# A change to a kernel

A Trainium2 kernel in raw Bass. Each change is traced through the code before it is run; then its result is given, and at the end why.

## The inputs

The reference program's inputs, by name, type and shape:

~~~text
x: float32 [64, 32, 128]
itok_B_0_7: int32 [64]
itok_B_6_14: int32 [64]
L0_cond_Wi: float32 [8, 128, 512]
L0_cond_bi: float32 [8, 512]
L0_cond_Wo: float32 [8, 512, 128]
L0_cond_bo: float32 [8, 128]
L0_cond_gamma: float32 [8, 128]
L0_cond_beta: float32 [8, 128]
L1_cond_ln_g: float32 [128]
L1_cond_ln_b: float32 [128]
L1_cond_subj_emb: float32 [32, 64]
L1_cond_hyp_w1: float32 [64, 128]
L1_cond_hyp_b1: float32 [128]
L1_cond_hyp_w2: float32 [128, 128]
L1_cond_hyp_b2: float32 [128]
L1_cond_sty_w1: float32 [128, 64]
L1_cond_sty_b1: float32 [64]
L1_cond_sty_w2: float32 [64, 256]
L1_cond_sty_b2: float32 [256]
L1_cond_router_w: float32 [128, 8]
L1_cond_exp_w1: float32 [8, 128, 512]
L1_cond_exp_b1: float32 [8, 512]
L1_cond_exp_w2: float32 [8, 512, 128]
L1_cond_exp_b2: float32 [8, 128]
~~~

## The kernel

This version passes the check below. Parts that the changes do not touch are left out, as marked.

~~~python
from contextlib import ExitStack
import concourse.bass as bass
from concourse import mybir
F32 = mybir.dt.float32
I32 = mybir.dt.int32
U32 = mybir.dt.uint32
ALU = mybir.AluOpType
ACT = mybir.ActivationFunctionType
AX = mybir.AxisListType
P = 128
class Chain:
    def __init__(self, engine, semaphore):
        self.engine, self.semaphore, self.count = engine, semaphore, 0
    def mark(self, instruction):
        self.count += 1
        instruction.then_inc(self.semaphore, 1)
    def link(self, instruction):
        self.mark(instruction)
        self.join()
    def join(self):
        self.engine.wait_ge(self.semaphore, self.count)
def build(nc, x, expert_of, subject_of, Wi, bi, Wo, bo, gamma, beta, ln_g, ln_b, subj_emb, hyp_w1, hyp_b1,
          hyp_w2, hyp_b2, sty_w1, sty_b1, sty_w2, sty_b2, router_w, exp_w1, exp_b1, exp_w2, exp_b2, out):
    NS, S, D = x.shape
    E, _, FF = Wi.shape
    NU, SE = subj_emb.shape
    SH, SH2 = sty_w1.shape
    N = NS * S
    FT = FF // P
    TT = N // P
    SPT = P // S
    C = 512
    NB = N // C
    SB = C // S
    TB = C // P
    K = 2
    assert D == P
    G = SPT
    NW = (NS - E) // G + E
    NW2 = (K * N - E) // P + E
    assert NW % 2 == 0 and G * S == P
    NPAIR = NW // 2
    NP = N + P
# ... lines 44 to 52 stand in the diff
    def windows_for(n):
# ... lines 54 to 62 left out
    with ExitStack() as ctx:
        def sb(name, shape, dt=F32):
            return ctx.enter_context(nc.sbuf_tensor(name, shape, dt))
        def sem(name):
            return ctx.enter_context(nc.semaphore(name))
        bank = [ctx.enter_context(nc.psum_tensor(f"bank{i}", [P, 512], F32)) for i in range(8)]
        iota_row = sb("iota_row", [P, P])
# ... lines 70 to 72 left out
        iota_part = sb("iota_part", [P, 1])
        iota_diag = sb("iota_diag", [P, P])
        ident = sb("ident", [P, P])
        tri = sb("tri", [P, P])
        ones = sb("ones", [P, P])
# ... lines 78 to 80 left out
        upto = sb("upto", [P, 2 * E, 2 * E])
# ... lines 82 to 84 left out
        half_diag = sb("half_diag", [NS, NS, 2])
# ... lines 86 to 97 stand in the diff
        ids_col = sb("ids_col", [P, 2], I32)
# ... lines 99 to 109 left out
        quarter = sb("quarter", [P, E])
# ... lines 111 to 132 left out
        half_loc = sb("half_loc", [P, 1])
# ... lines 134 to 157 left out
        sty = sb("sty", [NU, 2 * D])
# ... lines 159 to 169 stand in the diff
        y = sb("y", [P, NW, D])
# ... lines 171 to 188 left out
        chosen = sb("chosen", [P, 2, 1 + TB, E])
        slot_part = sb("slot_part", [P, TB, K, E])
        slot_f = sb("slot_f", [P, TB, K])
# ... lines 192 to 219 stand in the diff
            emb_mm emb_out style_mm style_out small_out sub_mm sub_out xt_mm xt_act xt_dve film_mm film_ready
# ... lines 221 to 227 stand in the diff
        x_landed = [sem(f"x_landed{i}") for i in range(2)]
# ... lines 229 to 238 stand in the diff
        def expert_at(engine, words, w):
            return engine.snap(words[w // 2] // FIELD ** (w % 2) % E * FF, min_val=0, max_val=(E - 1) * FF)
        def gain_at(engine, words, w):
# ... lines 242 to 252 stand in the diff
        def _(sp):
            sp.dma_start(ids_all[:], expert_of.partition_broadcast(P)).then_inc(s["ids"], 16)
# ... lines 255 to 259 left out
            def load_wo(e):
                sp.dma_start(wo_sb[:, e * FF:(e + 1) * FF].rearrange("p (t d) -> p t d", t=FT),
                             Wo[e].rearrange("(t p) d -> p t d", p=P)).then_inc(s["wo"], 16)
# ... lines 263 to 269 stand in the diff
                    sp.wait_ge(s["up_done"], q - RING + 1)
                sp.dma_start(win_w[:, q % RING, :], weights[bass.ds(e, 1), :, :].rearrange("o p f -> p (o f)"))\
                    .then_inc(ring_landed[q % RING], 16)
            def store_y(w):
                sp.wait_ge(s["y_ready"], w + 1)
                sp.dma_start(y_rows[w * P:(w + 1) * P, :], y[:, w, :]).then_inc(s["y_stored"], 16)
            sp.wait_ge(s["words_ready"], 1)
            words = []
            for w in range(NW):
                load_word(sp, words, w)
# ... lines 280 to 315 stand in the diff
                sp.dma_start(o_all[:, t, :], o_tokens[:, t, :]).then_inc(o_landed[i], 16)
# ... lines 317 to 323 left out
        def _(pool):
            own = Chain(pool, s["pool_own"])
            G_ = nc.gpsimd
            def count(dst, pattern, base=0, step=0):
                return G_.iota(dst, pattern=pattern, base=base, channel_multiplier=step,
                               allow_small_or_imprecise_dtypes=True)
# ... lines 330 to 352 left out
            G_.memset(minus_half[:], -0.5).then_inc(s["consts2"], 1)
            for dst, src in ((gamma_all[:], gamma), (beta_all[:], beta), (b2_all[:], exp_b2)):
                pool.dma_start(dst, src.rearrange("e d -> (e d)").partition_broadcast(P)).then_inc(s["gains"], 16)
            for dst, src in ((b1_r[:], exp_b1), (rw[:], router_w), (cols[:, LG:LG + 1], col(ln_g)),
# ... lines 357 to 365 stand in the diff
                G_.memset(pack_weight[:, :, k], float(E ** k)).then_inc(s["masks"], 1)
            own.link(G_.memset(chosen[:, 0, 0, :], 0.0))
            count(chosen[0:1, 0, 0, :], [[RS, E]]).then_inc(s["masks"], 1)
# ... lines 369 to 372 left out
            def root_time(b):
                pool.wait_ge(s["time_var"], b + 1)
                G_.tensor_tensor(root[:], root[:], minus_half[:], ALU.pow).then_inc(s["time_root"], 1)
# ... lines 376 to 417 stand in the diff
            V = nc.vector
            samples = lambda v: v.rearrange("p (a n) -> p a n", n=S)
# ... lines 420 to 424 left out
            V.tensor_scalar(tri[:], iota_diag[:], 0.0, None, ALU.is_gt).then_inc(s["dve_const"], 1)
# ... lines 426 to 435 left out
            own.link(V.tensor_reduce(number[:], same[:], AX.X, ALU.add))
# ... lines 437 to 443 stand in the diff
            own.link(V.tensor_scalar(rest_w, rest_s, 1.0, None, ALU.min))
# ... lines 445 to 490 left out
            def sort_x(i):
# ... lines 492 to 504 stand in the diff
                V.tensor_scalar(x_w[:, w, :], x_t[:, bass.ds(start, P)], bo_c[:, w:w + 1], None, ALU.add)\
# ... lines 506 to 510 left out
            def late_constants():
                V.tensor_tensor(cmat[:], ident[:], sample_mean[:], ALU.subtract).then_inc(s["dve_const"], 1)
                dve.wait_ge(s["params_late"], 4 * 16)
                V.tensor_scalar(cols[:, LBN:LBN + 1], cols[:, LB:LB + 1], -1.0 / S ** 0.5, None, ALU.mult)\
                    .then_inc(s["dve_const"], 1)
                dve.wait_ge(s["masks"], 15)
                own.link(V.tensor_tensor(pack_mat[:], ident[:, 0:40].rearrange("p (a b) -> p a b", b=8), pack_weight[:],
                                         ALU.mult))
                V.tensor_reduce(pack_col[:], pack_mat[:], AX.X, ALU.add).then_inc(s["dve_const"], 1)
# ... lines 520 to 531 stand in the diff
                V.scalar_tensor_tensor(y_index[:], half_loc[:], 2.0, iota_part[:], ALU.mult, ALU.add)\
# ... lines 533 to 569 left out
            def var_time(b):
                dve.wait_ge(s["time_squared"], b + 1)
                own.link(V.tensor_reduce(root[:], samples(squared[:]), AX.X, ALU.add))
                V.tensor_scalar(root[:], root[:], 1e-8, None, ALU.add).then_inc(s["time_var"], 1)
# ... lines 574 to 594 left out
                V.tensor_tensor(lead[:], top[:, :, 0], top[:, :, 1], ALU.subtract).then_inc(s["lead_ready"], 1)
# ... lines 596 to 600 left out
            def place_pairs(b):
                dve.wait_ge(s["rank_mm"], b + 1)
                rank = bank[7][:, 64:64 + TB * E].rearrange("p (t e) -> p t e", e=E)
                own.link(V.tensor_tensor(slot_part[:], hot[:], rank.unsqueeze(2).to_broadcast([P, TB, K, E]), ALU.mult))
                own.link(V.tensor_reduce(slot_f[:], slot_part[:], AX.X, ALU.add))
# ... lines 606 to 617 stand in the diff
            for p in range(NPAIR):
                norm1_moments(p)
                if p == 1:
                    number_rows()
# ... lines 622 to 694 stand in the diff
            for w in range(NW2):
                if w + 2 < NW2:
# ... lines 697 to 702 stand in the diff
                dve.wait_ge(o_landed[i], 16)
# ... lines 704 to 707 left out
        def _(act):
            A = nc.scalar
# ... lines 710 to 718 left out
            def sort_x(i):
                act.wait_ge(s["xt_mm"], i + 1)
                A.copy(x_t[:, 0:N].rearrange("p (n h j) -> p j h n", h=2, j=S // 2)[:, i * 4:(i + 1) * 4],
                       bank[i][:].rearrange("p (j h n) -> p j h n", j=4, h=2)).then_inc(s["xt_act"], 1)
            act.wait_ge(s["consts"], 6)
            A.activation(table_call[:], half_col[:], ACT.Exp).then_inc(s["act_own"], 1)
            act.wait_ge(s["style_params"], 6 * 16)
            act.wait_ge(s["emb_mm"], 1)
            A.copy(emb_t[:], bank[6][0:SE, 0:NU]).then_inc(s["emb_out"], 1)
# ... lines 728 to 734 stand in the diff
            act.wait_ge(s["act_own"], 2)
            A.activation(soft[:, 1, :], soft[:, 2, :], ACT.Exp, scale=-1.0).then_inc(s["act_own"], 1)
# ... lines 737 to 742 stand in the diff
            A.copy(bi_c[:], bank[5][:, 0:FT * NW].rearrange("p (a n) -> p a n", a=FT)).then_inc(s["small_out"], 1)
# ... lines 744 to 751 left out
            words = []
            def affine(w):
# ... lines 754 to 762 left out
            def square_time(b):
                act.wait_ge(s["affine"], whole[b])
                if b == 0:
                    act.wait_ge(s["dve_const"], 3)
                else:
                    act.wait_ge(s["time_var"], b)
                A.activation(squared[:], h0_t[:, b * C:(b + 1) * C], ACT.Square, bias=cols[:, LBN:LBN + 1], scale=S ** -0.5)\
                    .then_inc(s["time_squared"], 1)
            def copy_rows(b):
                act.wait_ge(s["h_turned"], b + 1)
                A.copy(rows[:, b, :, :, 0:D], bank[6][:].rearrange("p (t d) -> p t d", t=TB).unsqueeze(2)
                       .to_broadcast([P, TB, K, D])).then_inc(s["rows_done"], 1)
            def gates(b):
                act.wait_ge(s["lead_ready"], b + 1)
                A.activation(gate[:], lead[:], ACT.Tanh, scale=0.5).then_inc(s["act_own"], 1)
                act.wait_ge(s["act_own"], 5 + b)
                for k, sign in enumerate((0.5, -0.5)):
                    A.activation(rows[:, b, :, k, D + 1], gate[:], ACT.Identity, bias=half_col[:], scale=sign)\
                        .then_inc(s["rows_done"], 1)
            for w in range(NW):
                gelu(w)
                if w == 0:
                    act.wait_ge(s["sub_mm"], 1)
                    A.copy(sorted_subject[:], bank[6][0:NU, 64:64 + NS]).then_inc(s["sub_out"], 1)
                if w == 1:
# ... lines 788 to 813 stand in the diff
                act.wait_ge(s["up_done"], NW + w + 1)
# ... lines 815 to 826 stand in the diff
            T = nc.tensor
            mm = T.matmul
# ... lines 829 to 832 left out
            def sort_x(i):
                pe.wait_ge(x_landed[i // 2], 32)
                for j in range(4):
                    t = 4 * i + j
                    last = mm(bank[i][:, j * P:(j + 1) * P], x_s[:, t, :], perm2[:], start=True, stop=True)
                last.then_inc(s["xt_mm"], 1)
# ... lines 839 to 911 left out
            def turn_z(p):
# ... lines 913 to 918 left out
                for h in range(2):
                    last = mm(bank[5][:, h * P:(h + 1) * P], z[:, p % 2, h, :], cmat[:], start=True, stop=True)
                last.then_inc(s["z_turned"], 1)
            def route(b):
                pe.wait_ge(s["film_done"], b + 1)
                if b == 0:
                    pe.wait_ge(s["small_out"], 3)
                    pe.wait_ge(s["rows_numbered"], 2)
# ... lines 927 to 932 stand in the diff
                if b:
                    pe.wait_ge(s["rows_done"], 3 * (b - 1) + 1)
                for t in range(TB):
                    last = T.transpose(bank[6][:, t * P:(t + 1) * P], hf[:, t * P:(t + 1) * P], ident[:])
# ... lines 937 to 942 stand in the diff
                for t in range(1, TB):
# ... lines 944 to 993 stand in the diff
                load_word2(pe, words2, w)
                expert = expert2_at(pe, words2, w, FF)
                if w == 0:
# ... lines 997 to 1002 stand in the diff
                              w2_sb[:, bass.ds(expert, FF)][:, ft * D:(ft + 1) * D], start=(ft == 0), stop=(ft == FT - 1))
                last.then_inc(s["down2_done"], 1)
# ... lines 1005 to 1007 left out
            for w in range(NW2):
                if w + 2 < NW2:
# ... lines 1010 to 1015 stand in the diff
        'L1_cond_hyp_w2', 'L1_cond_hyp_b2', 'L1_cond_sty_w1', 'L1_cond_sty_b1', 'L1_cond_sty_w2', 'L1_cond_sty_b2',
        'L1_cond_router_w', 'L1_cond_exp_w1', 'L1_cond_exp_b1', 'L1_cond_exp_w2', 'L1_cond_exp_b2']
def kernel(**inputs):
# ... lines 1019 to 1024 left out
    for name in _INS:
        a = _np.ascontiguousarray(inputs[name])
        arrays[f"in_{name}_dram"] = a
        args.append(nc.dram_tensor(f"in_{name}_dram", a.shape, _mybir.dt.from_np(a.dtype), kind="ExternalInput").ap())
    args.append(nc.dram_tensor("out_0_dram", inputs["x"].shape, _mybir.dt.float32, kind="ExternalOutput").ap())
# ... lines 1030 to 1032 left out
~~~

## The check

Each version is built for the chip and then run in the instruction-level simulator with its race detector on. The run must end, and the outputs must be finite and agree with the reference within bounds. A version can fail by a data race, a semaphore race, a deadlock, NaN or inf, wrong values, a read of memory that it has not written, or a refusal by the build. The simulator fills memory that was never written with NaN and refuses most reads of bytes that still belong to an earlier tile. The race detector takes semaphore waits and drains, with what follows from them, as order. Queue order serves between TensorE's matmuls and transposes, except in the row-tile case below; on another engine it does not order a compute instruction's write after an earlier compute instruction's read, whatever the distance. It also counts as data races, when nothing orders them, two engines on one PSUM bank and 32-partition quadrant, reads included; two matmuls from different row tiles of one tiling mode into one bank and quadrant; and two Pool instructions in which different Q7 cores both read or both write the same 16 partitions, the cores being counted from each operand's start partition. A wait on an engine's compute instruction covers its earlier compute instructions. Most reads of SBUF or PSUM bytes last written under another tensor's name are refused, padding included.

## Change 1, to the kernel above

~~~diff
--- before.py
+++ after.py
@@ -44,9 +44,13 @@
     RS = 2 * N
     ROW = D + 2
     TRASH = 1 + K * N
+    whole2 = lambda blocks: -(-(K * blocks * C - E * (P - 1)) // P)
+    PHASES = (whole2(2), whole2(3) - whole2(2), NW2 - whole2(3))
+    PHASE_AT = (0, PHASES[0], PHASES[0] + PHASES[1], NW2)
+    assert PHASES == (9, 8, 22)
     pair_rows = nc.dram_tensor("pair_rows", [E * RS, ROW], F32, kind="Internal").ap()
     y_rows = nc.dram_tensor("y_rows", [NW * P, D], F32, kind="Internal").ap()
-    o_rows = nc.dram_tensor("o_rows", [TRASH + NW2 * P, D], F32, kind="Internal").ap()
+    o_rows = nc.dram_tensor("o_rows", [TRASH + (NW2 + E) * P, D], F32, kind="Internal").ap()
     TPP = N // P
     def col(v):
         return v.rearrange("(p o) -> p o", o=1)
@@ -86,12 +90,11 @@
         half_of = sb("half_of", [NS, P])
         minus_half = sb("minus_half", [P, SB])
         expert_base = sb("expert_base", [P, E])
-        step_rows = sb("step_rows", [P, TT])
         trash = sb("trash", [P, NW2])
         pack_weight = sb("pack_weight", [P, 5, 8])
         pack_mat = sb("pack_mat", [P, 5, 8])
         pack_col = sb("pack_col", [P, 5])
-        zeros = sb("zeros", [P, ROW])
+        filler = sb("filler", [P, E, ROW])
         table_call = sb("table_call", [P, 1])
         tick = sb("tick", [P, 1])
         ids_all = sb("ids_all", [P, NS], I32)
@@ -159,11 +162,12 @@
         soft = sb("soft", [NU, 3, D])
         film_a = sb("film_a", [P, NS])
         film_b = sb("film_b", [P, NS])
-        RING = 6
+        RING = 8
         wo_sb = sb("wo_sb", [P, E * FF])
         w2_sb = sb("w2_sb", [P, E * FF])
         win_w = sb("win_w", [P, RING, FF])
-        x_s = sb("x_s", [P, S // 2, D])
+        o_all = sb("o_all", [P, TPP, K * D])
+        x_s = o_all[:, 0:S // 4, :].rearrange("p t (h d) -> p (t h) d", h=2)
         x_t = sb("x_t", [P, NP])
         x_w = sb("x_w", [P, NW, P])
         hidden = sb("hidden", [P, 3, FF])
@@ -192,28 +196,35 @@
         slot = sb("slot", [P, NB, TB * K], I32)
         rows = sb("rows", [P, NB, TB, K, ROW])
         counts = sb("counts", [P, 2, E])
-        steps2 = sb("steps2", [P, E, TT])
+        quota = sb("quota", [P, E])
+        taken = sb("taken", [P, E])
         windows2 = sb("windows2", [P, E])
         upto2 = sb("upto2", [P, E, E])
-        counted = sb("counted", [P, E])
         last2 = sb("last2", [P, E])
+        first2 = sb("first2", [P, E])
+        left2 = sb("left2", [P, E])
         cmp2 = sb("cmp2", [P, E])
         expert2 = sb("expert2", [P, 1])
         hot2 = sb("hot2", [P, E])
         picked = sb("picked", [P, 2, E])
         base2 = sb("base2", [P, 2])
         part128 = sb("part128", [P, 1])
+        from2 = sb("from2", [P, 1])
+        most2 = sb("most2", [P, 1])
+        begin2 = sb("begin2", [P, 1])
+        skipped = sb("skipped", [P, 1])
         row2 = sb("row2", [P, 1])
-        tail_table = sb("tail_table", [1, E], I32)
+        kept = sb("kept", [P, PHASES[2]])
         row_table = sb("row_table", [1, NW2], I32)
-        expert_words = sb("expert_words", [1, 5], I32)
+        expert_words = sb("expert_words", [1, 3, 5], I32)
         pairs = sb("pairs", [P, 8, ROW])
         h_t = sb("h_t", [P, 3, P])
         biased = sb("biased", [P, 2, D])
-        is_pad = sb("is_pad", [P, NW2])
+        moved = sb("moved", [P, NW2])
+        half_loc2 = sb("half_loc2", [P, 2])
         dest = sb("dest", [P, NW2], I32)
-        weighted = sb("weighted", [P, 3, D])
-        o_all = sb("o_all", [P, TPP, K * D])
+        OUTS = 12
+        weighted = sb("weighted", [P, OUTS, D])
         y_all = sb("y_all", [P, TPP * D])
         names = """ids expert_id subject_id style_params style_late biases params_late wo gains shifts w2 bias2
             consts consts2 consts3 masks pool_own dve_own act_own dve_const perm_ready hot_ready words_ready loc_ready
@@ -221,7 +232,7 @@
             idx_mm idx_read loc_mm bias_mm bias_out y_index_ready x_w_ready b1_mm b1_out rows_numbered
             up_done gelu_done down_done var1 root1 r_read y_ready var2 root2 z_ready z_turned affine
             y_stored time_squared time_var time_root film_done logits_mm h_turned rows_done
-            lead_ready chosen_ready carried rank_mm slots_done counts_mm tails_ready tails_zeroed
+            lead_ready chosen_ready carried filler_ready rank_mm slots_done counts_mm counts_read filled
             win2_ready win2_mm win2_out
             pairs_turned h_t_ready relu_done down2_done weighted_ready y_all_landed summed out_stored"""
         s = {name: sem(name) for name in names.split()}
@@ -229,10 +240,11 @@
         ring_landed = [sem(f"ring_landed{i}") for i in range(RING)]
         scattered = [sem(f"scattered{i}") for i in range(NB)]
         pairs_landed = [sem(f"pairs_landed{i}") for i in range(8)]
-        o_stored = [sem(f"o_stored{i}") for i in range(3)]
+        o_stored = [sem(f"o_stored{i}") for i in range(OUTS)]
         o_landed = [sem(f"o_landed{i}") for i in range(4)]
         block = ctx.enter_context(nc.Block())
         FIELD = E * (NS + 1)
+        ROUND = 12582912.0
         def load_word(engine, words, w):
             if w % 2 == 0:
                 words.append(engine.value_load(win_words[0:1, w // 2:w // 2 + 1], min_val=0, max_val=FIELD * FIELD - 1))
@@ -242,11 +254,17 @@
             return engine.snap(words[w // 2] // FIELD ** (w % 2) % E * D, min_val=0, max_val=(E - 1) * D)
         def start_at(engine, words, w):
             return engine.snap(words[w // 2] // FIELD ** (w % 2) // E % (FIELD // E) * S, min_val=0, max_val=N)
+        def phase_of(w):
+            return next(h for h in range(3) if w < PHASE_AT[h + 1])
         def load_word2(engine, words, w):
-            if w % 8 == 0:
-                words.append(engine.value_load(expert_words[0:1, w // 8:w // 8 + 1], min_val=0, max_val=E ** 8 - 1))
+            h = phase_of(w)
+            i, k = divmod(w - PHASE_AT[h], 8)
+            if k == 0:
+                words[h, i] = engine.value_load(expert_words[0:1, h, i:i + 1], min_val=0, max_val=E ** 8 - 1)
         def expert2_at(engine, words, w, step):
-            return engine.snap(words[w // 8] // E ** (w % 8) % E * step, min_val=0, max_val=(E - 1) * step)
+            h = phase_of(w)
+            i, k = divmod(w - PHASE_AT[h], 8)
+            return engine.snap(words[h, i] // E ** k % E * step, min_val=0, max_val=(E - 1) * step)
         def ring_use(q):
             return ring_landed[q % RING], 16 * (q // RING + 1)
         @block.sync
@@ -263,7 +281,9 @@
             def load_w2(e):
                 sp.dma_start(w2_sb[:, e * FF:(e + 1) * FF].rearrange("p (t d) -> p t d", t=FT),
                              exp_w2[e].rearrange("(t p) d -> p t d", p=P)).then_inc(s["w2"], 16)
-            for e in range(6):
+            sp.wait_ge(s["style_params"], 6 * 16)
+            sp.wait_ge(s["style_late"], 3 * 16)
+            for e in range(E - 2):
                 load_wo(e)
             def load_in(q, e, weights):
                 if q >= RING:
@@ -280,36 +300,35 @@
                 e = sp.snap(words[w // 2] // FIELD ** (w % 2) % E, min_val=0, max_val=E - 1)
                 load_in(w, e, Wi)
                 if w < 2:
-                    load_wo(6 + w)
-                if w >= RING:
-                    store_y(w - RING)
-                if 4 <= w < 4 + E:
-                    load_w2(w - 4)
-            for w in range(NW - RING, NW):
+                    load_wo(E - 2 + w)
+                if w == 2:
+                    sp.wait_ge(s["filler_ready"], 1)
+                    sp.dma_start(pair_rows.rearrange("(e r) c -> r e c", e=E)[0:P], filler[:]).then_inc(s["filled"], 16)
+                if 6 <= w < 6 + E:
+                    load_w2(w - 6)
+                if w >= 12:
+                    store_y(w - 12)
+            for w in range(NW - 12, NW):
                 store_y(w)
-            sp.wait_ge(s["win2_out"], 2)
             def load_pairs(w, row):
-                sp.dma_start(pairs[:, w % 8, :], pair_rows[bass.ds(row, P), :]).then_inc(pairs_landed[w % 8], 16)
-            first_rows = []
-            for w in range(4):
-                row = sp.value_load(row_table[0:1, w:w + 1], min_val=0, max_val=E * RS - P)
-                first_rows.append(row)
-                load_in(NW + w, sp.snap(row // RS, min_val=0, max_val=E - 1), exp_w1)
-            sp.wait_ge(s["tails_zeroed"], 16 * E)
-            for b in range(NB):
-                sp.wait_ge(scattered[b], 16 * TB * K)
-            for w in range(NW2):
-                if w < 4:
-                    row = first_rows[w]
-                else:
-                    row = sp.value_load(row_table[0:1, w:w + 1], min_val=0, max_val=E * RS - P)
                 if w >= 8:
                     sp.wait_ge(s["weighted_ready"], w - 7)
-                load_pairs(w, row)
-                if w >= 4:
-                    load_in(NW + w, sp.snap(row // RS, min_val=0, max_val=E - 1), exp_w1)
-            for i in range(3):
-                sp.wait_ge(o_stored[i], 16 * len(range(i, NW2, 3)))
+                sp.dma_start(pairs[:, w % 8, :], pair_rows[bass.ds(row, P), :]).then_inc(pairs_landed[w % 8], 16)
+            def load_window(w):
+                row = sp.value_load(row_table[0:1, w:w + 1], min_val=0, max_val=E * RS - P)
+                load_in(NW + w, sp.snap(row // RS, min_val=0, max_val=E - 1), exp_w1)
+                return row
+            for h in range(3):
+                sp.wait_ge(s["win2_out"], h + 1)
+                ahead = {w: load_window(w) for w in range(PHASE_AT[h], PHASE_AT[h] + 4)}
+                for b in ((0, 1), (2,), (3,))[h]:
+                    sp.wait_ge(scattered[b], 16 * TB * K)
+                for w in range(PHASE_AT[h], PHASE_AT[h + 1]):
+                    load_pairs(w, ahead[w])
+                    if w + 4 < PHASE_AT[h + 1]:
+                        ahead[w + 4] = load_window(w + 4)
+            for i in range(OUTS):
+                sp.wait_ge(o_stored[i], 16 * len(range(i, NW2, OUTS)))
             o_tokens = o_rows[1:1 + K * N, :].rearrange("(p t k) d -> p t (k d)", p=P, k=K)
             for i in range(4):
                 t = slice(i * TPP // 4, (i + 1) * TPP // 4)
@@ -357,9 +376,10 @@
                              (cols[:, LB:LB + 1], col(ln_b))):
                 pool.dma_start(dst, src).then_inc(s["params_late"], 16)
             G_.memset(ones[:], 1.0).then_inc(s["masks"], 1)
-            G_.memset(zeros[:], 0.0).then_inc(s["masks"], 1)
+            own.link(G_.memset(filler[:], 0.0))
+            count(filler[:, :, D], [[P, E]], base=TRASH + NW2 * P, step=1).then_inc(s["filler_ready"], 1)
+            G_.memset(taken[:], ROUND).then_inc(s["masks"], 1)
             count(expert_base[:], [[RS, E]]).then_inc(s["masks"], 1)
-            count(step_rows[:], [[P, TT]]).then_inc(s["masks"], 1)
             count(trash[:], [[P, NW2]], base=TRASH, step=1).then_inc(s["masks"], 1)
             count(part128[:], [[1, 1]], step=P).then_inc(s["masks"], 1)
             for k in range(8):
@@ -376,42 +396,50 @@
             def scatter_pairs(b, i):
                 if i == 0:
                     pool.wait_ge(s["rows_numbered"], 2)
+                    pool.wait_ge(s["filled"], 16)
                     pool.wait_ge(s["slots_done"], b + 1)
                     pool.wait_ge(s["rows_done"], 3 * (b + 1))
                 t, k = divmod(i, K)
                 pool.indirect_dma_start(pair_rows, bass.IndirectOffsetOnAxis(slot[:, b, i:i + 1], 0),
                                         rows[:, b, t, k, :], None).then_inc(scattered[b], 16)
+            def store_out(w):
+                pool.wait_ge(s["weighted_ready"], w + 1)
+                pool.indirect_dma_start(o_rows, bass.IndirectOffsetOnAxis(dest[:, w:w + 1], 0),
+                                        weighted[:, w % OUTS, :], None).then_inc(o_stored[w % OUTS], 16)
             for p in range(NPAIR):
                 root_of(p, 1)
-                if p in (4, 6, 9):
-                    root_time((4, 6, 9).index(p))
-                if p in (7, 8, 10):
-                    scatter_pairs(0, {7: 0, 8: 2, 10: 6}[p])
+                if p in (3, 5, 8):
+                    root_time((3, 5, 8).index(p))
+                if p in (6, 7, 9):
+                    scatter_pairs(0, {6: 0, 7: 2, 9: 6}[p])
+                if p == 10:
+                    scatter_pairs(1, 0)
                 root_of(p, 2)
-                if p in (7, 9):
-                    scatter_pairs(0, {7: 1, 9: 5}[p])
-                if p == 8:
+                if p in (6, 8):
+                    scatter_pairs(0, {6: 1, 8: 5}[p])
+                if p == 7:
                     scatter_pairs(0, 3)
                     scatter_pairs(0, 4)
-            scatter_pairs(0, 7)
-            for i in range(3):
+                if p == 9:
+                    scatter_pairs(0, 7)
+            for i in range(1, 4):
                 scatter_pairs(1, i)
             root_time(3)
-            for i in range(3, TB * K):
+            for i in range(4, TB * K):
                 scatter_pairs(1, i)
             for b in (2, 3):
                 for i in range(TB * K):
                     scatter_pairs(b, i)
+            for w in range(PHASE_AT[2]):
+                store_out(w)
             pool.wait_ge(s["y_index_ready"], 1)
             pool.wait_ge(s["y_stored"], 16 * NW)
             pool.indirect_dma_start(y_all[:], None, y_rows.rearrange("(r t) d -> r (t d)", t=TPP),
                                     bass.IndirectOffsetOnAxis(y_index[:], 0)).then_inc(s["y_all_landed"], 16)
-            for w in range(NW2):
-                pool.wait_ge(s["weighted_ready"], w + 1)
-                pool.indirect_dma_start(o_rows, bass.IndirectOffsetOnAxis(dest[:, w:w + 1], 0),
-                                        weighted[:, w % 3, :], None).then_inc(o_stored[w % 3], 16)
-            for i in range(3):
-                pool.wait_ge(o_stored[i], 16 * len(range(i, NW2, 3)))
+            for w in range(PHASE_AT[2], NW2):
+                store_out(w)
+            for i in range(OUTS):
+                pool.wait_ge(o_stored[i], 16 * len(range(i, NW2, OUTS)))
         @block.vector
         def _(dve):
             own = Chain(dve, s["dve_own"])
@@ -437,7 +465,7 @@
             full_s, rest_s, full_w, rest_w = (groups[:, 4 + i, :] for i in range(4))
             own.mark(V.scalar_tensor_tensor(smaller[:], idf_all[:], idf_col[:, 0:1], smaller[:], ALU.is_equal, ALU.mult))
             own.link(V.tensor_scalar(quarter[:], number[:], 1.0 / G, -(G - 1) / (2.0 * G), ALU.mult, ALU.add))
-            own.link(V.tensor_scalar(full_w, quarter[:], 12582912.0, 12582912.0, ALU.add, ALU.subtract))
+            own.link(V.tensor_scalar(full_w, quarter[:], ROUND, ROUND, ALU.add, ALU.subtract))
             own.mark(V.tensor_scalar(full_s, full_w, float(G), None, ALU.mult))
             own.link(V.scalar_tensor_tensor(rest_s, full_w, -float(G), number[:], ALU.mult, ALU.add))
             own.mark(V.tensor_reduce(in_expert[:], smaller[:], AX.X, ALU.add))
@@ -492,13 +520,13 @@
                 dve.wait_ge(s["xt_mm"], i + 1)
                 V.tensor_copy(x_sorted[:, i * 4:(i + 1) * 4], bank[i][:].rearrange("p (j h n) -> p j h n", j=4, h=2))\
                     .then_inc(s["xt_dve"], 1)
+            words = []
+            for w in range(0, 6, 2):
+                load_word(dve, words, w)
             sort_x(1)
             dve.wait_ge(s["style_mm"], 4)
             dve.wait_ge(s["style_late"], 3 * 16)
             V.tensor_tensor(sty[:], bank[7][0:NU, 4 * NS:4 * NS + 2 * D], sb2[:], ALU.add).then_inc(s["style_out"], 1)
-            words = []
-            for w in range(0, NW, 2):
-                load_word(dve, words, w)
             sort_x(3)
             def add_out_bias(w):
                 start = start_at(dve, words, w)
@@ -520,12 +548,12 @@
             def number_rows():
                 dve.wait_ge(s["idx_mm"], 1)
                 own.mark(V.tensor_scalar(row_number[:], bank[7][:, 128:128 + TT], part_in_sample[:, 0:1], None, ALU.add))
-                own.mark(V.tensor_copy(base2[:], bank[7][:, 160:162]))
+                own.mark(V.tensor_copy(half_loc2[:], bank[7][:, 160:162]))
                 V.tensor_copy(b1_c[:], bank[7][:, 192:192 + FT * E].rearrange("p (f e) -> p e f", f=FT))\
                     .then_inc(s["b1_out"], 1)
                 own.join()
                 tiles = row_number[:].rearrange("p (b t) -> p b t", b=NB)
-                own.mark(V.tensor_tensor(half_loc[:], base2[:, 0:1], base2[:, 1:2], ALU.subtract))
+                own.mark(V.tensor_tensor(half_loc[:], half_loc2[:, 0:1], half_loc2[:, 1:2], ALU.subtract))
                 V.tensor_scalar(rows[:, :, :, 0, D], tiles, float(K), 1.0, ALU.mult, ALU.add).then_inc(s["rows_numbered"], 1)
                 V.tensor_scalar(rows[:, :, :, 1, D], tiles, float(K), 2.0, ALU.mult, ALU.add).then_inc(s["rows_numbered"], 1)
                 own.join()
@@ -606,12 +634,49 @@
                 V.tensor_copy(slot[:, b, :], slot_f[:].rearrange("p t k -> p (t k)")).then_inc(s["slots_done"], 1)
                 V.tensor_reduce(chosen[:, (b + 1) % 2, 0, :], chosen[:, b % 2].rearrange("p t e -> p e t"), AX.X, ALU.add)\
                     .then_inc(s["carried"], 1)
+            def plan(h):
+                last = h == 2
+                dve.wait_ge(s["counts_mm"], h + 1)
+                V.tensor_tensor(counts[:, 1, :], bank[7][:, 128:128 + E], expert_base[:], ALU.subtract)\
+                    .then_inc(s["counts_read"], 1)
+                dve.wait_ge(s["counts_read"], h + 1)
+                own.link(V.tensor_scalar(quota[:], counts[:, 1, :], 1.0 / P, (P - 1) / (2.0 * P) * (1 if last else -1),
+                                         ALU.mult, ALU.add))
+                own.link(V.scalar_tensor_tensor(windows2[:], quota[:], ROUND, taken[:], ALU.add, ALU.subtract))
+                own.link(V.tensor_tensor(upto2[:], upto[:, 0:E, 0:E], windows2[:].unsqueeze(1).to_broadcast([P, E, E]), ALU.mult))
+                own.link(V.tensor_reduce(last2[:], upto2[:], AX.X, ALU.add))
+                own.mark(V.tensor_tensor(first2[:], last2[:], windows2[:], ALU.subtract))
+                own.link(V.tensor_scalar(cmp2[:], last2[:], iota_part[:, 0:1], None, ALU.is_le))
+                own.mark(V.scalar_tensor_tensor(counts[:, 0, :], first2[:], ROUND, taken[:], ALU.add, ALU.subtract))
+                own.link(V.tensor_reduce(expert2[:], cmp2[:], AX.X, ALU.add))
+                own.link(V.tensor_scalar(expert2[:], expert2[:], float(E - 1), None, ALU.min))
+                own.link(V.tensor_scalar(hot2[:], iota_row[:, 0:E], expert2[:, 0:1], None, ALU.is_equal))
+                own.link(V.tensor_tensor(picked[:], counts[:], hot2[:].unsqueeze(1).to_broadcast([P, 2, E]), ALU.mult))
+                own.link(V.tensor_reduce(base2[:], picked[:], AX.X, ALU.add))
+                own.mark(V.scalar_tensor_tensor(from2[:], base2[:, 0:1], -float(P), part128[:], ALU.mult, ALU.add))
+                own.link(V.tensor_scalar(most2[:], base2[:, 1:2], float(P), 0.0, ALU.subtract, ALU.max))
+                own.link(V.tensor_tensor(begin2[:], from2[:], most2[:], ALU.min))
+                own.mark(V.tensor_tensor(skipped[:], from2[:], begin2[:], ALU.subtract))
+                V.scalar_tensor_tensor(row2[:], expert2[:], float(RS), begin2[:], ALU.mult, ALU.add).then_inc(s["win2_ready"], 1)
+            def keep_plan(h):
+                n, at = PHASES[h], PHASE_AT[h]
+                dve.wait_ge(s["win2_mm"], h + 1)
+                own.mark(V.tensor_copy(row_table[:, at:at + n], bank[7][0:1, 192:192 + n]))
+                if h == 2:
+                    own.mark(V.tensor_scalar(kept[:], bank[7][:, 256:256 + n], iota_part[:, 0:1], None, ALU.is_le))
+                V.tensor_copy(expert_words[:, h, :], bank[7][0:1, 160:165]).then_inc(s["win2_out"], 1)
+                if h < 2:
+                    own.link(V.tensor_scalar(left2[:], first2[:], float(n), -1.0, ALU.subtract, ALU.mult))
+                    own.link(V.scalar_tensor_tensor(left2[:], left2[:], 0.0, windows2[:], ALU.max, ALU.min))
+                    own.link(V.tensor_tensor(taken[:], taken[:], left2[:], ALU.add))
             dve.wait_ge(s["xt_act"], 2)
             dve.wait_ge(s["xt_dve"], 2)
             dve.wait_ge(s["bias_out"], 1)
             for w in range(6):
                 add_out_bias(w)
             late_constants()
+            for w in range(6, NW, 2):
+                load_word(dve, words, w)
             for w in range(6, 14):
                 add_out_bias(w)
             film_tables()
@@ -622,73 +687,55 @@
                 if p < 4:
                     add_out_bias(14 + 2 * p)
                     add_out_bias(15 + 2 * p)
-                if p in (4, 6):
-                    var_time((p - 4) // 2)
-                if p in (6, 8):
-                    choose((p - 6) // 2)
-                if p in (5, 7):
-                    film((p - 5) // 2)
-                if p in (7, 9):
-                    place_pairs((p - 7) // 2)
-                if p == 9:
-                    var_time(2)
-                if p == 10:
-                    film(2)
                 if p:
                     norm2_apply(p - 1)
+                if p in (5, 7):
+                    choose((p - 5) // 2)
+                if p in (3, 5, 8):
+                    var_time((3, 5, 8).index(p))
+                if p in (6, 8):
+                    place_pairs((p - 6) // 2)
+                if p in (4, 6, 9):
+                    film((4, 6, 9).index(p))
+                if p == 9:
+                    plan(0)
+                if p == 10:
+                    choose(2)
                 norm1_apply(p)
                 norm2_moments(p)
+                if p == 10:
+                    keep_plan(0)
             norm2_apply(NPAIR - 1)
-            choose(2)
+            place_pairs(2)
             var_time(3)
-            place_pairs(2)
+            plan(1)
             film(3)
+            keep_plan(1)
             choose(3)
-            place_pairs(3)
-            dve.wait_ge(s["counts_mm"], 1)
-            counts_at = bank[7][:, 128:128 + E]
-            own.link(V.tensor_tensor(counts[:, 1, :], counts_at, expert_base[:], ALU.subtract))
-            V.tensor_copy(tail_table[:], counts_at[0:1, :]).then_inc(s["tails_ready"], 1)
-            own.link(V.tensor_tensor(steps2[:], counts[:, 1, :].unsqueeze(2).to_broadcast([P, E, TT]),
-                                     step_rows[:].unsqueeze(1).to_broadcast([P, E, TT]), ALU.is_gt))
-            own.link(V.tensor_reduce(windows2[:], steps2[:], AX.X, ALU.add))
-            own.link(V.tensor_tensor(upto2[:], upto[:, 0:E, 0:E], windows2[:].unsqueeze(1).to_broadcast([P, E, E]), ALU.mult))
-            own.link(V.tensor_reduce(last2[:], upto2[:], AX.X, ALU.add))
-            own.mark(V.tensor_tensor(counts[:, 0, :], last2[:], windows2[:], ALU.subtract))
-            own.link(V.tensor_scalar(cmp2[:], last2[:], iota_part[:, 0:1], None, ALU.is_le))
-            own.link(V.tensor_reduce(expert2[:], cmp2[:], AX.X, ALU.add))
-            own.link(V.tensor_scalar(expert2[:], expert2[:], float(E - 1), None, ALU.min))
-            own.link(V.tensor_scalar(hot2[:], iota_row[:, 0:E], expert2[:, 0:1], None, ALU.is_equal))
-            own.link(V.tensor_tensor(picked[:], counts[:], hot2[:].unsqueeze(1).to_broadcast([P, 2, E]), ALU.mult))
-            own.link(V.tensor_reduce(base2[:], picked[:], AX.X, ALU.add))
-            own.link(V.scalar_tensor_tensor(row2[:], base2[:, 0:1], -float(P), part128[:], ALU.mult, ALU.add))
-            own.link(V.tensor_tensor(row2[:], row2[:], base2[:, 1:2], ALU.min))
-            V.scalar_tensor_tensor(row2[:], expert2[:], float(RS), row2[:], ALU.mult, ALU.add).then_inc(s["win2_ready"], 1)
-            dve.wait_ge(s["win2_mm"], 1)
-            V.tensor_copy(row_table[:], bank[6][0:1, 0:NW2]).then_inc(s["win2_out"], 1)
-            V.tensor_copy(expert_words[:], bank[6][0:1, 64:69]).then_inc(s["win2_out"], 1)
-            dve.wait_ge(s["win2_out"], 2)
-            words2 = []
+            words2 = {}
+            turned_bank = (bank[2], bank[5])
             def copy_turned(w):
                 dve.wait_ge(s["pairs_turned"], w + 1)
                 if w >= 3:
                     dve.wait_ge(s["up_done"], NW + w - 2)
-                V.tensor_copy(h_t[:, w % 3, :], bank[5 + w % 2][:, 0:P]).then_inc(s["h_t_ready"], 1)
+                V.tensor_copy(h_t[:, w % 3, :], turned_bank[w % 2][:, 0:P]).then_inc(s["h_t_ready"], 1)
             def find_rows(w):
-                pair = pairs[:, w % 8, :]
-                own.link(V.scalar_tensor_tensor(is_pad[:, w:w + 1], pair[:, D:D + 1], 0.0, trash[:, w:w + 1],
-                                                ALU.is_equal, ALU.mult))
-                own.mark(V.tensor_tensor(dest[:, w:w + 1], is_pad[:, w:w + 1], pair[:, D:D + 1], ALU.add))
+                pair_id = pairs[:, w % 8, D:D + 1]
+                if phase_of(w) < 2:
+                    own.mark(V.tensor_copy(dest[:, w:w + 1], pair_id))
+                else:
+                    k = w - PHASE_AT[2]
+                    own.link(V.scalar_tensor_tensor(moved[:, w:w + 1], pair_id, trash[:, w:w + 1], kept[:, k:k + 1],
+                                                    ALU.subtract, ALU.mult))
+                    own.mark(V.tensor_tensor(dest[:, w:w + 1], moved[:, w:w + 1], trash[:, w:w + 1], ALU.add))
             def weigh(w):
                 load_word2(dve, words2, w)
                 bias = expert2_at(dve, words2, w, D)
-                if w == 0:
-                    dve.wait_ge(s["gains"], 3 * 16)
                 dve.wait_ge(s["down2_done"], w + 1)
                 own.link(V.tensor_tensor(biased[:, w % 2, :], bank[3 + w % 2][:, 0:D], b2_all[:, bass.ds(bias, D)], ALU.add))
-                if w >= 3:
-                    dve.wait_ge(o_stored[w % 3], 16 * (w // 3))
-                V.tensor_scalar(weighted[:, w % 3, :], biased[:, w % 2, :], pairs[:, w % 8, D + 1:D + 2], None, ALU.mult)\
+                if w >= OUTS:
+                    dve.wait_ge(o_stored[w % OUTS], 16 * (w // OUTS))
+                V.tensor_scalar(weighted[:, w % OUTS, :], biased[:, w % 2, :], pairs[:, w % 8, D + 1:D + 2], None, ALU.mult)\
                     .then_inc(s["weighted_ready"], 1)
             for w in range(2):
                 copy_turned(w)
@@ -697,6 +744,12 @@
                     copy_turned(w + 2)
                 find_rows(w)
                 weigh(w)
+                if w == 0:
+                    place_pairs(3)
+                if w == 1:
+                    plan(2)
+                if w == 2:
+                    keep_plan(2)
             dve.wait_ge(s["y_all_landed"], 16)
             for i in range(4):
                 t = slice(i * TPP // 4, (i + 1) * TPP // 4)
@@ -728,7 +781,6 @@
             layer(0, hyp_t[:], SH, ACT.Relu, cols[:, HB1:HB1 + 1])
             layer(1, hyp2_t[:], SH, ACT.Identity, cols[:, HB2:HB2 + 1])
             layer(2, sty_t[:], SH2, ACT.Relu, cols[0:SH2, SB1:SB1 + 1])
-            sort_x(0)
             act.wait_ge(s["style_out"], 4)
             A.activation(soft[:, 2, :], sty[:, 0:D], ACT.Abs).then_inc(s["act_own"], 1)
             A.activation(soft[:, 0, :], sty[:, 0:D], ACT.Relu).then_inc(s["style_out"], 1)
@@ -737,6 +789,7 @@
             act.wait_ge(s["act_own"], 3)
             A.activation(soft[:, 1, :], soft[:, 1, :], ACT.Ln, bias=1.0).then_inc(s["style_out"], 1)
             A.activation(table_call[:], half_col[:], ACT.Gelu).then_inc(s["act_own"], 1)
+            sort_x(0)
             sort_x(2)
             act.wait_ge(s["bias_mm"], 1)
             A.copy(bo_c[:], bank[5][:, FT * NW:(FT + 1) * NW]).then_inc(s["bias_out"], 1)
@@ -788,26 +841,22 @@
                     act.wait_ge(s["film_mm"], 1)
                     A.copy(film_a[:], bank[6][:, 128:128 + NS]).then_inc(s["small_out"], 1)
                     A.copy(film_b[:], bank[6][:, 256:256 + NS]).then_inc(s["small_out"], 1)
-                if w >= 7:
-                    affine(w - 7)
-                if w in (10, 14, 20):
-                    square_time((10, 14, 20).index(w))
+                if w >= 6:
+                    affine(w - 6)
+                if w in (9, 13, 19):
+                    square_time((9, 13, 19).index(w))
+                if w in (13, 17):
+                    copy_rows((w - 13) // 4)
                 if w in (15, 19):
-                    copy_rows((w - 15) // 4)
-                if w in (17, 21):
-                    gates((w - 17) // 4)
-            for w in range(NW - 7, NW):
+                    gates((w - 15) // 4)
+            for w in range(NW - 6, NW):
                 affine(w)
-            square_time(3)
             copy_rows(2)
             gates(2)
+            square_time(3)
             copy_rows(3)
             gates(3)
-            act.wait_ge(s["tails_ready"], 1)
-            for e in range(E):
-                row = act.value_load(tail_table[0:1, e:e + 1], min_val=0, max_val=E * RS - P)
-                act.dma_start(pair_rows[bass.ds(row, P), :], zeros[:]).then_inc(s["tails_zeroed"], 16)
-            words2 = []
+            words2 = {}
             def relu(w):
                 load_word2(act, words2, w)
                 bias = expert2_at(act, words2, w, FT)
@@ -815,12 +864,13 @@
                 if w >= 3:
                     act.wait_ge(s["down2_done"], w - 2)
                 for ft in range(FT):
-                    A.activation(hidden[:, w % 3, ft * P:(ft + 1) * P], bank[w % 3][:, ft * P:(ft + 1) * P], ACT.Relu,
+                    A.activation(hidden[:, w % 3, ft * P:(ft + 1) * P], bank[w % 2][:, ft * P:(ft + 1) * P], ACT.Relu,
                                  bias=b1_flat[:, bass.ds(bias, FT)][:, ft:ft + 1]).then_inc(s["relu_done"], 1)
             b1_flat = b1_c[:].rearrange("p e f -> p (e f)")
-            act.wait_ge(s["win2_out"], 2)
             act.wait_ge(s["b1_out"], 1)
             for w in range(NW2):
+                if w in PHASE_AT:
+                    act.wait_ge(s["win2_out"], PHASE_AT.index(w) + 1)
                 relu(w)
         @block.tensor
         def _(pe):
@@ -927,6 +977,10 @@
                     pe.wait_ge(s["b1_out"], 1)
                 else:
                     pe.wait_ge(s["slots_done"], b)
+                    if b >= 2:
+                        pe.wait_ge(s["counts_read"], b - 1)
+                    if b == 3:
+                        pe.wait_ge(s["win2_out"], 2)
                 for t in range(TB):
                     last = mm(bank[7][:, t * E:(t + 1) * E], hf[:, t * P:(t + 1) * P], rw[:], start=True, stop=True)
                 last.then_inc(s["logits_mm"], 1)
@@ -937,6 +991,8 @@
                 last.then_inc(s["h_turned"], 1)
             def rank(b):
                 pe.wait_ge(s["chosen_ready"], b + 1)
+                if b == 2:
+                    pe.wait_ge(s["win2_out"], 1)
                 at = bank[7][:, 64:64 + TB * E]
                 taken = chosen[:, b % 2].rearrange("p t e -> p (t e)")
                 mm(at, tri[:], taken[:, E:], start=True, stop=False)
@@ -944,50 +1000,61 @@
                     mm(at[:, t * E:], ones[:], taken[:, E:(TB - t + 1) * E], start=False, stop=False)
                 mm(at.rearrange("p (t e) -> p t e", e=E), ones[:], chosen[:, b % 2, 0, :].unsqueeze(1).to_broadcast([P, TB, E]),
                    start=False, stop=True).then_inc(s["rank_mm"], 1)
+            def count_pairs(h):
+                pe.wait_ge(s["carried"], 2 + h)
+                mm(bank[7][:, 128:128 + E], ones[:], chosen[:, h % 2, 0, :], start=True, stop=True).then_inc(s["counts_mm"], 1)
+            def turn_plan(h):
+                pe.wait_ge(s["win2_ready"], h + 1)
+                pe.wait_ge(s["dve_const"], 3)
+                mm(bank[7][0:1, 192:192 + PHASES[h]], row2[:], ident[:, 0:PHASES[h]], start=True, stop=True)
+                if h == 2:
+                    mm(bank[7][:, 256:256 + PHASES[h]], skipped[:].to_broadcast([P, P]), ident[:, 0:PHASES[h]],
+                       start=True, stop=True)
+                mm(bank[7][0:1, 160:165], expert2[:], pack_col[:], start=True, stop=True).then_inc(s["win2_mm"], 1)
             for w in range(2):
                 up(w)
             sort_subjects()
             for w in range(NW):
                 if w + 2 < NW:
                     up(w + 2)
+                if w % 2 and w >= 5:
+                    turn_z((w - 5) // 2)
+                if w in (11, 15, 21):
+                    route((11, 15, 21).index(w))
                 if w in (13, 17):
-                    route((w - 13) // 4)
-                if w in (15, 19):
-                    rank((w - 15) // 4)
+                    rank((w - 13) // 4)
+                if w == 19:
+                    count_pairs(0)
+                if w == 21:
+                    turn_plan(0)
                 down(w)
                 if w == 0:
                     sort_film()
                 if w == 1:
                     find_numbers()
-                if w % 2 and w >= 5:
-                    turn_z((w - 5) // 2)
             turn_z(NPAIR - 2)
-            route(2)
             turn_z(NPAIR - 1)
             rank(2)
+            count_pairs(1)
+            turn_plan(1)
             route(3)
-            rank(3)
-            pe.wait_ge(s["carried"], NB)
-            mm(bank[7][:, 128:128 + E], ones[:], chosen[:, NB % 2, 0, :], start=True, stop=True).then_inc(s["counts_mm"], 1)
-            pe.wait_ge(s["win2_ready"], 1)
-            pe.wait_ge(s["rows_done"], 3 * (NB - 1) + 1)
-            pe.wait_ge(s["dve_const"], 3)
-            mm(bank[6][0:1, 0:NW2], row2[:], ident[:, 0:NW2], start=True, stop=True)
-            mm(bank[6][0:1, 64:69], expert2[:], pack_col[:], start=True, stop=True).then_inc(s["win2_mm"], 1)
-            pe.wait_ge(s["win2_out"], 2)
-            words2 = []
+            words2 = {}
+            turned_bank = (bank[2], bank[5])
             def turn_pairs(w):
                 pe.wait_ge(pairs_landed[w % 8], 16 * (w // 8 + 1))
                 if w >= 2:
                     pe.wait_ge(s["h_t_ready"], w - 1)
-                T.transpose(bank[5 + w % 2][:, 0:P], pairs[:, w % 8, 0:D], ident[:]).then_inc(s["pairs_turned"], 1)
+                elif w == 0:
+                    pe.wait_ge(s["gelu_done"], FT * NW)
+                    pe.wait_ge(s["affine"], NW)
+                T.transpose(turned_bank[w % 2][:, 0:P], pairs[:, w % 8, 0:D], ident[:]).then_inc(s["pairs_turned"], 1)
             def up2(w):
                 pe.wait_ge(s["h_t_ready"], w + 1)
-                if w >= 3:
-                    pe.wait_ge(s["relu_done"], FT * (w - 2))
+                if w >= 2:
+                    pe.wait_ge(s["relu_done"], FT * (w - 1))
                 pe.wait_ge(*ring_use(NW + w))
                 for ft in range(FT):
-                    last = mm(bank[w % 3][:, ft * P:(ft + 1) * P], win_w[:, (NW + w) % RING, ft * P:(ft + 1) * P],
+                    last = mm(bank[w % 2][:, ft * P:(ft + 1) * P], win_w[:, (NW + w) % RING, ft * P:(ft + 1) * P],
                               h_t[:, w % 3, :], start=True, stop=True)
                 last.then_inc(s["up_done"], 1)
             def down2(w):
@@ -997,6 +1064,8 @@
                     pe.wait_ge(s["w2"], 16 * E)
                 if w >= 2:
                     pe.wait_ge(s["weighted_ready"], w - 1)
+                else:
+                    pe.wait_ge(s["r_read"], NW)
                 for ft in range(FT):
                     pe.wait_ge(s["relu_done"], FT * w + ft + 1)
                     last = mm(bank[3 + w % 2][:, 0:D], hidden[:, w % 3, ft * P:(ft + 1) * P],
@@ -1010,6 +1079,12 @@
                     turn_pairs(w + 2)
                 if w + 1 < NW2:
                     up2(w + 1)
+                if w == 0:
+                    rank(3)
+                if w == 1:
+                    count_pairs(2)
+                if w == 2:
+                    turn_plan(2)
                 down2(w)
 _INS = ['x', 'itok_B_0_7', 'itok_B_6_14', 'L0_cond_Wi', 'L0_cond_bi', 'L0_cond_Wo', 'L0_cond_bo', 'L0_cond_gamma',
         'L0_cond_beta', 'L1_cond_ln_g', 'L1_cond_ln_b', 'L1_cond_subj_emb', 'L1_cond_hyp_w1', 'L1_cond_hyp_b1',
~~~

### Trace

1. Hunks in order.
 - Constants: `PHASES`, `PHASE_AT`, larger `o_rows`.
 - SBUF: `zeros` and `step_rows` go. `filler`, `taken`, `kept`, `moved` and others come. `RING` goes 6→8, `weighted` 3→12 slots, and `x_s` becomes a view of `o_all`.
 - Semaphores: `filler_ready`, `filled` and `counts_read` come, `tails_*` go, `o_stored` becomes 12.
 - `load_word2`/`expert2_at` are keyed by phase.
 - SP: early waits before `load_wo`, the filler DMA, later `store_y`, three phases.
 - Pool: constants rewritten (`masks` increments), scatters moved, `store_out`.
 - DVE: word loads moved, `half_loc2`, `plan`, `keep_plan`, a new pair loop.
 - ACT: `sort_x(0)` moved, affine/square/copy/gates moved, tail zeroing removed, `relu` on `bank[w % 2]`.
 - PE: bank 7 waits, `count_pairs`, `turn_plan`, turned banks 2 and 5, `up2` on two banks.

2. Shapes. NB=4 and C=512 give N=2048. With P=128, E=8, K=2: NW2 = 4088//128 + 8 = 39. `whole2(2)` = ceil(1032/128) = 9 and `whole2(3)` = ceil(2056/128) = 17, so `PHASES` = (9, 8, 22) and the assert holds. S=32, NS=64, NW=22 and NPAIR=11 fit `x_s` having S/2=16 tiles. The view takes `o_all[:, 0:8, :]`, split into 16 tiles of 128, the same 16 tiles.

3. Space. `win_w` grows 4096 B, `weighted` 4608 B, `filler` over `zeros` 3640 B. `x_s` gives back 8192 B and `steps2` plus `step_rows` 576 B. Net is about 3.5 KiB per partition; the total cannot be formed from the printed declarations.

4. Can the filler cover every row read? Window begin is `min(from2, max(count-128, 0))`. With count ≥ 128 the window ends at or before count, on scattered rows. With count < 128 it reads rows 0..127, which the DMA from `filler` wrote for each expert. Scatters follow through `pool.wait_ge(s["filled"], 16)`. Filler ids run from 9089 to 10112, and `o_rows` has 4097 + 47·128 = 10113 rows. In bounds.

5. Rounding. For count 128k+127, the floor quota is k+0.992−0.496, rounding to k. For 128k+1 the ceiling quota is k+0.504, rounding to k+1. `taken` starts at `ROUND`, where the fp32 spacing is 1, so subtracting it is exact. `kept` is 1 for partition ≥ skipped; repeated rows go to `trash`. No duplicated destination is found.

6. Pool constants: removed is `G_.memset(zeros[:], 0.0).then_inc(s["masks"], 1)` and `count(step_rows[:], ...).then_inc(s["masks"], 1)`. Added with `masks` is only `G_.memset(taken[:], ROUND)`. The filler pair increments `pool_own` and `filler_ready`.

7. Count the printed increments before: ones 1, zeros 2, expert_base 3, step_rows 4, trash 5, part128 6, eight `pack_weight` memsets 14, `count(chosen[0:1, 0, 0, :], ...)` 15. After: ones 1, taken 2, expert_base 3, trash 4, part128 5, eight memsets 13, chosen 14.

8. Who waits? `late_constants` still has `dve.wait_ge(s["masks"], 15)`. In the passing code 15 is exactly the printed total, with the `chosen` seed as the fifteenth. Could an unseen line also increment `masks`? Lines 330 to 352 and 369 to 372 are left out. The former precede the printed `consts2` increment, and the latter stand where `root_of` has to be defined. If one more existed before the `chosen` seed, the old wait would have stopped at the last `pack_weight` memset and not covered the `chosen` seed. On the printed increments nothing brings the semaphore from 14 to 15.

9. Consequence. DVE calls `late_constants()` after the first six `add_out_bias` calls. It stops before `pack_mat`, so `own.link(V.tensor_tensor(pack_mat...` and the increment after `pack_col` never issue. DVE never reaches `norm1_moments(0)`. Likely, SP then waits in `store_y` on `y_ready`, Pool in `root_of`/`root_time` for moments, and PE for later DVE results. None of these can add to `masks`, so the stop is permanent.

10. Remaining places: the phase interleave. PE at w=0 issues `rank(3)`, which needs `choose(3)`, issued by DVE before its pair loop; then `down2(0)`. DVE runs `weigh(0)` then `place_pairs(3)`. PE at w=1 waits `carried` 4, reachable, then issues `down2(1)`. DVE runs `plan(2)` after `weigh(1)`, and `turn_plan(2)` precedes `down2(2)`. This is no cycle.

11. Bank 7. `count_pairs` waits on `carried`, after the `rank` read. `turn_plan` waits `win2_ready`, after the counts read. `rank(2)` waits `win2_out` 1 and `route(3)` waits `win2_out` 2. The Trainium skill's PSUM page counts any two engines on one bank and quadrant at once as a collision, and these waits separate them here. Banks 2 and 5 on first reuse are covered by `gelu_done` and `affine`; banks 3 and 4 by `r_read`.

12. `weighted` reuse at w=12 waits `o_stored[0]` ≥ 16. Pool reaches `store_out(0)` after scatter block 3, whose slots come from `place_pairs(3)` at DVE w=0. Closed. `pairs` reuse waits `weighted_ready`, and `find_rows(w)` reads the ids earlier on DVE, joined by the next `own.link`.

13. Weighing: the new window arithmetic and bank sharing hold on the printed lines. The certain fault, on every schedule, is the count of `masks`: 14 increments against a wait for 15. The residual doubt is an unseen increment in the omitted Pool lines. The forecast is that DVE stays at that wait and the run never ends.

Verdict before the run: it deadlocks (chance of passing: 14 in 100).

### Result

The version deadlocked.

~~~text
DeadlockException: Deadlock detected!
simulate(): machine quiescent with 25 timeline(s) still parked — deadlock:
  core 0 I-1411: parked on SemWait { wait: SyncWait { sync_type: semaphore, id: 149, ant_name: Some("var1"), wait_mode: sem_ge_imm, wait_value: Some(1), wait_reg: None }, receive_overhead_ns: 35 }
  core 0 I-1933: parked on SemWait { wait: SyncWait { sync_type: semaphore, id: 115, ant_name: Some("masks"), wait_mode: sem_ge_imm, wait_value: Some(15), wait_reg: None }, receive_overhead_ns: 7 }
[cut]
~~~

## Trying a fix

Steps 6 to 9 found this fault. The message parks I-1933 on `masks` with wait value 15, the value in `late_constants`; the printed Pool increments end at 14. I-1411, on `var1` for 1, is likely Pool's downstream wait. The rest is cut.

~~~diff
--- before.py
+++ after.py
@@ -542,5 +542,5 @@
                 V.tensor_scalar(cols[:, LBN:LBN + 1], cols[:, LB:LB + 1], -1.0 / S ** 0.5, None, ALU.mult)\
                     .then_inc(s["dve_const"], 1)
-                dve.wait_ge(s["masks"], 15)
+                dve.wait_ge(s["masks"], 14)
                 own.link(V.tensor_tensor(pack_mat[:], ident[:, 0:40].rearrange("p (a b) -> p a b", b=8), pack_weight[:],
                                          ALU.mult))
~~~

The `chosen` seed is now the fourteenth increment, so a wait for 14 is reachable and still covers `pack_weight`, `taken`, `expert_base`, `trash`, `part128` and the seed. Filler is ordered separately by `filler_ready`. The risks are a left-out wait on `masks` for 15 and a second fault in the phases, bank sharing or SBUF total that the early stop hid. The phase order recounted on the printed lines shows no cycle, so passing is likely. Chance of passing: 86 in 100.

The patched version passed the check.

The run confirms that a wait for 14 ends the deadlock and that the values agree; the patched version was not run on a chip. The patch cures the fault: the wait again stands for the full count, `chosen` seed included. It gives up no overlap and no part of the change. The printed lines show no other wait on `masks` to mend. I-1411 as Pool's wait rests on left-out lines, as its "likely" concedes.

## Why change 1 failed

The rule is arithmetic in the code: a wait must not exceed the increments that can reach it. Before the change the fixed number in `late_constants` equalled the printed total, which made the wait both reachable and long enough to cover the last increment. A chip would be harmed too (not run): the Trainium skill's page on debugging hangs lists unsatisfiable semaphore waits as a cause of hangs.

The trace in hindsight. The forecast before the run was right, and for the right cause; steps 6, 7 and 8 decided it and hold. The pass with the wait at 14 bears out that the count is reachable, and the deadlock shows that no unseen line brought it to 15.

In step 9, "SP then waits in `store_y` on `y_ready`" rests on left-out lines: SP also waits on `up_done` inside `load_in`, and the lines that raise `y_ready` are not printed.

The patched version leaves the windows, the phase order, bank 7 and the `weighted` reuse of steps 4, 5, 10, 11 and 12 unchanged. Its pass supports their closings in the simulator only. In step 11, "these waits separate them here" says more than the waits named there show: at `w == 21` PE issues `route(2)` and then `turn_plan(0)`, and the first `win2_ready` comes from `plan(0)`, which DVE issues before `choose(2)`. How `choose(2)` reads the logits in bank 7 stands in left-out lines, and the printed lines do not show that read ordered against the matmuls of `turn_plan(0)`.

To carry over. When a change adds, removes, moves or redirects instructions that increment a counted semaphore, recount its increments in order. Check that every fixed wait on it can still be reached and still covers the instructions it is there for, including waits in functions that the change does not touch.
